# A change to a kernel

A Trainium2 kernel in raw Bass. Each change is traced through the code before it is run; then its result is given, and at the end why.

## The inputs

From the reference program:

~~~python
kernel_name = 'mk_adj_ffn_d4_adj_r2_a8bc15'
~~~

The reference program's inputs, by name, type and shape:

~~~text
x: float32 [1354, 128]
adj: float32 [1354, 1354]
L0_gnn_W1: float32 [64, 128]
L0_gnn_W2: float32 [64, 64]
L0_gnn_W3: float32 [64, 128]
L0_gnn_U1: float32 [2, 128, 128]
L0_gnn_U2: float32 [2, 128, 128]
L0_gnn_ln_g: float32 [128]
L0_gnn_ln_b: float32 [128]
L0_ffn_router_w: float32 [8, 128]
L0_ffn_w1: float32 [8, 128, 128]
L0_ffn_b1: float32 [8, 128]
L0_ffn_w2: float32 [8, 128, 128]
L0_ffn_b2: float32 [8, 128]
L1_gnn_W: float32 [128, 128]
L1_gnn_a: float32 [64, 1]
L1_gnn_gamma: float32 [128]
L1_gnn_beta: float32 [128]
L1_ffn_sW1: float32 [128, 128]
L1_ffn_sb1: float32 [128]
L1_ffn_sW2: float32 [128, 128]
L1_ffn_sb2: float32 [128]
L1_ffn_sW3: float32 [128, 128]
L1_ffn_sb3: float32 [128]
L1_ffn_eW1: float32 [4, 128, 128]
L1_ffn_eb1: float32 [4, 128]
L1_ffn_eW2: float32 [4, 128, 64]
L1_ffn_eb2: float32 [4, 64]
L1_ffn_eW3: float32 [4, 64, 128]
L1_ffn_eb3: float32 [4, 128]
L1_ffn_gW: float32 [128, 4]
L1_ffn_gb: float32 [4]
L2_gnn_W: float32 [128, 128]
L2_gnn_b: float32 [128]
L2_gnn_S: float32 [256]
L2_ffn_gamma: float32 [128]
L2_ffn_beta: float32 [128]
L2_ffn_Wr: float32 [128, 8]
L2_ffn_br: float32 [8]
L2_ffn_W1: float32 [8, 128, 256]
L2_ffn_b1: float32 [8, 256]
L2_ffn_W2: float32 [8, 256, 128]
L2_ffn_b2: float32 [8, 128]
L3_gnn_Wqkv: float32 [128, 384]
L3_gnn_bqkv: float32 [384]
L3_gnn_Wout: float32 [128, 128]
L3_gnn_bout: float32 [128]
L3_gnn_graph_bias: float32 [1, 1, 1]
L3_ffn_Wg: float32 [8, 128]
L3_ffn_bg: float32 [8]
L3_ffn_W1: float32 [8, 512, 128]
L3_ffn_b1: float32 [8, 512]
L3_ffn_W2: float32 [8, 128, 512]
L3_ffn_b2: float32 [8, 128]
~~~

## The kernel

This version passes the check below. Parts that the changes do not touch are left out, as marked.

~~~python
import math
from contextlib import ExitStack
import concourse.bass as bass
from concourse import mybir
F32 = mybir.dt.float32
ALU = mybir.AluOpType
ACT = mybir.ActivationFunctionType
AX = mybir.AxisListType
P = 128
N = 1354
T = (N + P - 1) // P
NP = T * P
# ... lines 13 to 20 left out
TOP_P = 0.9
STEPS = 2
SEGMENTS, SELECT_ROUNDS, HALVINGS = (11, 8), (4, 3), (0, 4)
# ... lines 24 to 28 left out
        self.ps = ctx.enter_context(nc.psum_tensor("psum", [P, 8, BANK], F32))
        def sb(name, shape):
            return ctx.enter_context(nc.sbuf_tensor(name, shape, F32))
# ... lines 32 to 39 left out
    def sems(self, *names):
        return [self.sem(n) for n in names]
# ... lines 42 to 49 left out
        self.nc, self.engine, self.sem, self.count = nc, engine, sem, 0
    def link(self, ins):
        self.mark(ins)
        self.engine.wait_ge(self.sem, self.count)
    def mark(self, ins):
        self.count += 1
        ins.then_inc(self.sem, 1)
def per_node(column):
    return column.unsqueeze(2).broadcast_to([P, T, P])
def over_tiles(row, width=P):
# ... lines 60 to 77 left out
def turn_tiles(pe, core, src, turned, first_bank=0):
# ... lines 79 to 84 left out
def layernorm_stage(core, name, affine=None, prefetch=None):
# ... lines 86 to 89 left out
        def sb(n, shape):
            return ctx.enter_context(nc.sbuf_tensor(f"{name}_{n}", shape, F32))
        centred, square = sb("centred", [P, by_dve, P]), sb("square", [P, T, P])
        total, neg_mean, sums, var, root, rstd, t1, shift = [sb(f"stat{i}", [P, T]) for i in range(8)]
# ... lines 94 to 183 left out
    LOGITS, OUT = 7, 4
    def __init__(self, core, ctx, name, experts, wr, bias, b_out, comb, second_softmax, add_n, extra, feats):
        self.core, self.nc, self.experts, self.cols = core, core.nc, experts, experts + extra
        self.comb, self.second_softmax, self.add_n, self.extra, self.feats = comb, second_softmax, add_n, extra, feats
        def sb(n, shape):
            return ctx.enter_context(core.nc.sbuf_tensor(f"{name}_{n}", shape, F32))
# ... lines 190 to 239 left out
        nc, core, comb, experts, cols = self.nc, self.core, self.comb, self.experts, self.cols
# ... lines 241 to 244 left out
        chain = self.chain = Chain(nc, dve, self.steps)
# ... lines 246 to 262 left out
        chain.link(nc.vector.scalar_tensor_tensor(out=lg2[:], in0=eq1[:], scalar=-1e30, in1=lg[:],
                                                  op0=ALU.mult, op1=ALU.add))
# ... lines 265 to 285 left out
def ffn_stage(core, name, affine, router_inputs, experts, parts, func, w1, b1, w2, comb, feats):
# ... lines 287 to 289 left out
    with ExitStack() as ctx:
        def sb(n, shape):
            return ctx.enter_context(nc.sbuf_tensor(f"{name}_{n}", shape, F32))
# ... lines 293 to 306 left out
        with nc.Block() as block:
# ... lines 308 to 357 left out
            def _(dve):
                router.choose(dve)
                router.add_biases(dve)
                for e in range(experts):
                    for g, (a, b) in enumerate(GROUPS):
# ... lines 363 to 368 left out
                        for t in range(a, b):
                            add = nc.vector.scalar_tensor_tensor(
# ... lines 371 to 373 left out
def deep_ffn_stage(core, name, router_inputs, experts, w1, b1, w2, b2, w3, comb, feats):
    nc = core.nc
    with ExitStack() as ctx:
        def sb(n, shape):
            return ctx.enter_context(nc.sbuf_tensor(f"{name}_{n}", shape, F32))
# ... lines 379 to 386 left out
        order = [(1, 0)]
# ... lines 388 to 395 left out
        with nc.Block() as block:
# ... lines 397 to 459 left out
            def _(dve):
                router.choose(dve)
                router.add_biases(dve)
                for e in range(experts):
                    for g, (a, b) in enumerate(GROUPS):
# ... lines 465 to 470 left out
                        for t in range(a, b):
                            add = nc.vector.scalar_tensor_tensor(
# ... lines 473 to 480 left out
        self.heads, self.count = heads, heads * T
# ... lines 482 to 501 left out
class Mixing:
    TURN, OUT = 3, 6
    def __init__(self, core, ctx, name, items, values, width, out, out_width, source=None):
        nc = self.nc = core.nc
        self.core, self.items, self.values, self.width = core, items, values, width
# ... lines 507 to 512 left out
         *self.kept) = core.sems(*[f"{name}_{s}" for s in ("probs_ready", "turned", "out_made", "out_read",
                                                           "kept0", "kept1", "kept2")])
# ... lines 515 to 597 left out
def row_attention(core, h, layer, out):
# ... lines 599 to 608 left out
    with ExitStack() as ctx:
        def sb(n, shape):
            return ctx.enter_context(nc.sbuf_tensor(f"{name}_{n}", shape, F32))
# ... lines 612 to 618 left out
        probs = sb("probs", [P, probs_slots, NP])
        turned_probs = sb("turned_probs", [P, turned_slots, NP])
        row_max, neg_src, top, neg_max, sums, inv = [sb(n, [P, T * heads]) for n in (
            "row_max", "neg_src", "top", "neg_max", "sums", "inv")]
# ... lines 623 to 657 left out
        with nc.Block() as block:
# ... lines 659 to 746 left out
            def _(act):
# ... lines 748 to 779 left out
                for k in range(len(items) + (4 if columns else 1)):
                    if k < len(items):
# ... lines 782 to 786 left out
                        nc.scalar.activation(probs[:, k % probs_slots, 0:N], masked[:, k % masked_slots, :], ACT.Exp,
                                             bias=neg_max[:, k:k + 1], scale=1.0 - slope,
                                             accum_out=sums[:, k:k + 1]).then_inc(exp_made, 1)
# ... lines 790 to 803 left out
            def _(dve):
# ... lines 805 to 852 left out
                def invert(t):
                    ks = slice(t * heads, (t + 1) * heads)
                    dve.wait_ge(exp_made, heads * (t + 1))
                    nc.vector.reciprocal(inv[:, ks], sums[:, ks]).then_inc(inv_made, 1)
# ... lines 857 to 877 left out
                for g, (a, b) in enumerate(GROUPS):
                    dve.wait_ge(node_made, g + 1)
                    y = core.banks(g, 1, (b - a) * P).rearrange("p (t c) -> p t c", c=P)
                    if layer == 2:
                        rep = bias_rep[:].unsqueeze(1).broadcast_to([P, b - a, P])
                        ins = nc.vector.tensor_tensor(ht[:, a:b, :], y, rep, ALU.add)
                    else:
                        ins = nc.vector.tensor_copy(ht[:, a:b, :], y)
# ... lines 886 to 903 left out
def gat_norm_stage(core, name, out, gain_dram, shift_dram):
    nc = core.nc
    with ExitStack() as ctx:
        def sb(n, shape):
            return ctx.enter_context(nc.sbuf_tensor(f"{name}_{n}", shape, F32))
        centred, square, stats = sb("centred", [P, T, P]), sb("square", [P, T, P]), sb("stats", [P, 6, T])
        gain, shift = sb("gain", [P, P]), sb("shift", [P, P])
        steps, loaded, var_ready, root_ready, n_ready = core.sems(
# ... lines 912 to 930 left out
def gat_sigmoid_stage(core, name, out):
    nc = core.nc
    steps, exp_ready = core.sems(*[f"{name}_{s}" for s in ("steps", "exp_ready")])
# ... lines 934 to 957 left out
        self.order = [(p, i, g) for p in range(pairs) for i in range(2) for g in range(3)]
# ... lines 959 to 970 left out
def masked_attention(core, h):
# ... lines 972 to 974 left out
    last = N - (T - 1) * P
# ... lines 976 to 984 left out
    with ExitStack() as ctx:
        def sb(n, shape):
            return ctx.enter_context(nc.sbuf_tensor(f"{name}_{n}", shape, F32))
# ... lines 988 to 992 left out
        masked, probs = sb("masked", [P, slots, N]), sb("probs", [P, slots, NP])
        turned_probs = sb("turned_probs", [P, turned_slots, blocks, P])
        neg_max, sums, inv = [sb(n, [P, T * heads]) for n in ("neg_max", "sums", "inv")]
        mixed, inv_rep = sb("mixed", [P, 2, P]), sb("inv_rep", [P, 2, P])
        b = h["g3_b"]
        (loaded, adj_in0, adj_in1, adj_in2, made, v_made, q_kept, k_kept, v_kept, small, edge_made, bias_made, scored,
         maxed, exp_made, turned, kept_act, kept_dve, inv_made, inv_spread, mixed_made, cleared, x_added) = core.sems(
# ... lines 1000 to 1019 left out
        with nc.Block() as block:
# ... lines 1021 to 1026 left out
            def _(pe):
# ... lines 1028 to 1052 left out
                def turn(u):
                    k, g, n = item(u), u[2], units.at[u]
                    if n >= 2:
                        before = units.order[n - 2]
# ... lines 1057 to 1096 left out
            def keep(engine, copy, u, kept):
# ... lines 1098 to 1111 left out
            def _(act):
# ... lines 1113 to 1123 left out
                for p in range(1, pairs + 3):
                    if p <= pairs:
                        for k in (2 * p - 2, 2 * p - 1):
# ... lines 1127 to 1130 left out
                            nc.scalar.activation(probs[:, k % slots, 0:N], masked[:, k % slots, :], ACT.Exp,
                                                 bias=neg_max[:, k:k + 1], scale=-1.0,
                                                 accum_out=sums[:, k:k + 1]).then_inc(exp_made, 1)
# ... lines 1134 to 1140 left out
            def _(dve):
# ... lines 1142 to 1144 left out
                nc.vector.memset(probs[:, :, N:NP], 0.0).then_inc(cleared, 1)
# ... lines 1146 to 1167 left out
                for g, (a, e) in enumerate(GROUPS):
                    dve.wait_ge(v_made, g + 1)
                    y = core.banks(6 + g % 2, 1, (e - a) * P).rearrange("p (t c) -> p t c", c=P)
                    rep = v_bias[:].unsqueeze(1).broadcast_to([P, e - a, P])
                    nc.vector.tensor_tensor(v[:, a:e, :], y, rep, ALU.add).then_inc(v_kept, 1)
                nc.vector.tensor_tensor(core.x[:], core.x[:], over_tiles(o_bias[:]), ALU.add).then_inc(x_added, 1)
                for p in range(pairs + 4):
# ... lines 1175 to 1180 left out
                    if p >= 3 and p % 2 == 1 and (p - 3) // 2 < T:
                        t = (p - 3) // 2
                        dve.wait_ge(exp_made, heads * (t + 1))
                        nc.vector.reciprocal(inv[:, t * heads:(t + 1) * heads],
                                             sums[:, t * heads:(t + 1) * heads]).then_inc(inv_made, 1)
                        dve.wait_ge(inv_made, t + 1)
# ... lines 1187 to 1191 left out
                    if p >= 4 and p % 2 == 0 and (p - 4) // 2 < T:
                        t = (p - 4) // 2
                        raw, rep = units.at[2 * t + 2, 0, 2], units.at[2 * t + 2, 1, 2]
                        dve.wait_ge(kept_act, units.kept_before(raw, units.by_act))
                        dve.wait_ge(kept_dve, units.kept_before(rep, units.by_dve))
# ... lines 1197 to 1217 left out
def scores_stage(core, name, feats, w, probs, sums):
# ... lines 1219 to 1222 left out
    with ExitStack() as ctx:
        def sb(n, shape, dtype=F32):
            return ctx.enter_context(nc.sbuf_tensor(f"{name}_{n}", shape, dtype))
# ... lines 1226 to 1230 left out
        loaded, low_made, q_made, k_made, low_kept, q_parts, k_parts, rests, stacked, scored, maxed, negated, done = core.sems(
            *[f"{name}_{s}" for s in ("loaded", "low_made", "q_made", "k_made", "low_kept", "q_parts", "k_parts",
                                      "rests", "stacked", "scored", "maxed", "negated", "done")])
        with nc.Block() as block:
# ... lines 1235 to 1264 left out
            def _(act):
# ... lines 1266 to 1276 left out
                for t in range(T):
                    act.wait_ge(negated, t + 2)
                    nc.scalar.activation(probs[:, t, 0:N], probs[:, t, 0:N], ACT.Exp, bias=neg_max[:, t:t + 1],
                                         accum_out=sums[:, t:t + 1]).then_inc(done, 1)
            @block.vector
            def _(dve):
                nc.vector.memset(zeros[:], 0.0).then_inc(negated, 1)
                dve.wait_ge(k_parts, 1)
                nc.vector.tensor_tensor(rest_k[:], core.banks(3, 3, NP), k12[:], ALU.subtract).then_inc(rests, 1)
                nc.vector.tensor_copy(k31[upper, :], k12[upper, :]).then_inc(stacked, 1)
                dve.wait_ge(q_parts, 1)
                nc.vector.tensor_tensor(rest_q[:], core.banks(0, 3, NP), q1[:], ALU.subtract).then_inc(rests, 1)
                nc.vector.tensor_copy(q13[lower, :], q1[lower, :]).then_inc(stacked, 1)
                dve.wait_ge(k_parts, 2)
                nc.vector.tensor_tensor(k31[lower, :], rest_k[lower, :], k2[lower, :],
                                        ALU.subtract).then_inc(stacked, 1)
# ... lines 1293 to 1296 left out
                nc.vector.tensor_tensor(q13[upper, :], rest_q[upper, :], q2[upper, :],
                                        ALU.subtract).then_inc(stacked, 1)
                dve.wait_ge(negated, 1)
                for t in range(T):
                    dve.wait_ge(scored, t + 1)
                    nc.vector.tensor_tensor_reduce(probs[:, t, 0:N], core.banks(3 * (t % 2), 3, N), zeros[:], 1.0,
                                                   -3e38, ALU.add, ALU.max, row_max[:, t:t + 1]).then_inc(maxed, 1)
# ... lines 1304 to 1309 stand in the diff
    bf16 = mybir.dt.bfloat16
    lower, upper = slice(0, da), slice(da, 2 * da)
    segments = SEGMENTS[0]
    with ExitStack() as ctx:
        def sb(n, shape, dtype=F32):
            return ctx.enter_context(nc.sbuf_tensor(f"{name}_{n}", shape, dtype))
# ... lines 1316 to 1319 left out
        neg_max, tops = sb("neg_max", [P, T]), sb("tops", [P, T, 8 * segments])
        (loaded, low_made, q_made, k_made, low_kept, q_parts, k_parts, rests, stacked, scored, topped, negated, done,
         cand_done, started) = core.sems(
# ... lines 1323 to 1325 left out
        with nc.Block() as block:
# ... lines 1327 to 1356 left out
            def _(act):
# ... lines 1358 to 1368 left out
                for t in range(T):
                    act.wait_ge(negated, t + 1)
                    nc.scalar.activation(probs[:, t, 0:N], core.banks(3 * (t % 2), 3, N), ACT.Exp,
                                         bias=neg_max[:, t:t + 1], accum_out=sums[:, t:t + 1]).then_inc(done, 1)
# ... lines 1373 to 1375 left out
            def _(dve):
                start(started)
                dve.wait_ge(k_parts, 1)
                nc.vector.tensor_tensor(rest_k[:], core.banks(3, 3, NP), k12[:], ALU.subtract).then_inc(rests, 1)
                nc.vector.tensor_copy(k31[upper, :], k12[upper, :]).then_inc(stacked, 1)
                dve.wait_ge(q_parts, 1)
                nc.vector.tensor_tensor(rest_q[:], core.banks(0, 3, NP), q1[:], ALU.subtract).then_inc(rests, 1)
                nc.vector.tensor_copy(q13[lower, :], q1[lower, :]).then_inc(stacked, 1)
                dve.wait_ge(k_parts, 2)
                nc.vector.tensor_tensor(k31[lower, :], rest_k[lower, :], k2[lower, :],
                                        ALU.subtract).then_inc(stacked, 1)
# ... lines 1387 to 1390 left out
                nc.vector.tensor_tensor(q13[upper, :], rest_q[upper, :], q2[upper, :],
                                        ALU.subtract).then_inc(stacked, 1)
                for t in range(T):
                    dve.wait_ge(scored, t + 1)
                    for s in range(segments):
                        width = min(P, N - s * P)
                        ins = nc.vector.max(tops[:, t, 8 * s:8 * s + 8],
                                            core.ps[:, 3 * (t % 2) + s // 4, (s % 4) * P:(s % 4) * P + width])
                    ins.then_inc(topped, 1)
# ... lines 1400 to 1406 stand in the diff
    all_rounds = -(-N // 8)
    last = N - (T - 1) * P
    first_act = T - BY_ACT
    with ExitStack() as ctx:
        def sb(n, shape, dtype=F32):
            return ctx.enter_context(nc.sbuf_tensor(f"{name}_{n}", shape, dtype))
        low, middle, mass, room, flags, unseen, dropped, least = [sb(n, [P, T]) for n in (
            "low", "middle", "mass", "room", "flags", "unseen", "dropped", "least")]
        neg_middle, relu_sum, sign_sum = [sb(n, [P, T]) for n in ("neg_middle", "relu_sum", "sign_sum")]
        ordered, gate, upto, out_of = [sb(n, [P, T, length]) for n in ("ordered", "gate", "upto", "out_of")]
        largest, keep, before = sb("largest", [P, T, 8]), sb("keep", [P, T, 8]), sb("before", [P, T, 9])
# ... lines 1418 to 1425 stand in the diff
            def _(sp):
                run_sp(sp)
            @block.tensor
            def _(pe):
                run_pe(pe, probs_ready)
            @block.scalar
            def _(act):
                def halve(i):
                    act.wait_ge(middle_set, i + 1)
                    for n, t in enumerate(range(first_act, T)):
                        done = 2 * (i * BY_ACT + n)
                        nc.scalar.activation(below[:, t, 0:N], probs[:, t, 0:N], ACT.Relu, bias=neg_middle[:, t:t + 1],
                                             accum_out=relu_sum[:, t:t + 1]).then_inc(summed, 1)
                        if done:
                            act.wait_ge(summed, done)
                        nc.scalar.activation(junk, probs[:, t, 0:N], ACT.Sign, bias=neg_middle[:, t:t + 1],
                                             accum_out=sign_sum[:, t:t + 1]).then_inc(summed, 1)
                run_act(act, halvings, halve)
            @block.vector
            def _(dve):
                chain = Chain(nc, dve, steps)
                chain.mark(nc.vector.memset(any_row[:], 0.0))
                chain.mark(nc.vector.memset(flags[:], 0.0))
                chain.mark(nc.vector.memset(pause[:], 0.0))
# ... lines 1450 to 1454 left out
                if halvings:
                    chain.link(nc.vector.memset(low[:], math.exp(-REACH)))
                    for i in range(halvings):
                        ratio = math.exp(REACH / 2 ** (i + 1))
                        chain.link(nc.vector.tensor_scalar(middle[:], low[:], ratio, None, ALU.mult))
                        nc.vector.tensor_scalar(neg_middle[:, first_act:T], middle[:, first_act:T], -1.0, None,
                                                ALU.mult).then_inc(middle_set, 1)
                        for t in range(first_act):
                            ins = nc.vector.scalar_tensor_tensor(out=below[:, t, 0:N], in0=probs[:, t, 0:N],
                                                                 scalar=middle[:, t:t + 1], in1=probs[:, t, 0:N],
                                                                 op0=ALU.is_gt, op1=ALU.mult,
                                                                 accum_out=mass[:, t:t + 1])
                            (chain.link if t + 1 == first_act else chain.mark)(ins)
                        dve.wait_ge(summed, 2 * BY_ACT * (i + 1))
                        own = slice(first_act, T)
                        chain.link(nc.vector.tensor_scalar(mass[:, own], sign_sum[:, own], 0.5, N / 2,
                                                           ALU.mult, ALU.add))
                        chain.link(nc.vector.tensor_tensor(mass[:, own], mass[:, own], middle[:, own], ALU.mult))
                        chain.link(nc.vector.tensor_tensor(mass[:, own], mass[:, own], relu_sum[:, own], ALU.add))
                        chain.link(nc.vector.tensor_tensor(mass[:], mass[:], room[:], ALU.is_ge))
                        chain.link(nc.vector.tensor_tensor(middle[:], middle[:], mass[:], ALU.mult))
                        chain.link(nc.vector.tensor_tensor(low[:], low[:], middle[:], ALU.max))
                    chain.link(nc.vector.tensor_scalar(middle[:], low[:], math.exp(REACH / 2 ** halvings) * (1 + 1e-5),
                                                       None, ALU.mult))
                    width = N // segments + 1
                    for t in range(T):
                        ins = nc.vector.scalar_tensor_tensor(out=below[:, t, 0:N], in0=probs[:, t, 0:N],
                                                             scalar=middle[:, t:t + 1], in1=probs[:, t, 0:N],
                                                             op0=ALU.is_le, op1=ALU.mult,
                                                             accum_out=mass[:, t:t + 1])
                        (chain.link if t + 1 == T else chain.mark)(ins)
                        if t == 2:
                            between(dve)
                    for t in range(T):
                        for s in range(segments):
                            chain.mark(nc.vector.max(cand[:, t, 8 * s:8 * s + 8],
# ... lines 1491 to 1555 stand in the diff
                            nc.vector.tensor_copy(pause[:, 1:2], pause[:, 0:1]).then_inc(general, 1)
                            at[0] += 2
# ... lines 1558 to 1598 stand in the diff
    with ExitStack() as ctx:
        def sb(n, shape, stack=ctx):
            return stack.enter_context(nc.sbuf_tensor(f"g0_{n}", shape, F32))
        x1 = sb("x1", [P, T, P + 1])
        z = x1[:, :, 0:P]
        with ExitStack() as inner:
            xa, xf = sb("xa", [P, T, P + 1], inner), sb("xf", [P, T, P + 1], inner)
            xaf = sb("xaf", [P, NP], inner)
            probs, sums, thr = sb("probs", [P, T, NP], inner), sb("sums", [P, T], inner), sb("thr", [P, T], inner)
            cand = sb("cand", [P, T, 8 * SEGMENTS[0]], inner)
            w = {"w1": h["g0_w1"], "w2": h["g0_w2"], "w3": h["g0_w3"]}
            def start(started):
                nc.vector.memset(x1[:, :, P:P + 1], 1.0).then_inc(started, 1)
                nc.vector.memset(xa[:, :, P:P + 1], 1.0).then_inc(started, 1)
                nc.vector.memset(probs[:, :, N:NP], 0.0).then_inc(started, 1)
                nc.vector.tensor_copy(x1[:, :, 0:P], core.n[:]).then_inc(started, 1)
            first_scores_stage(core, "g0l0", core.nf, w, probs, sums, cand, start)
            def turn_probs(pe, t, probs_ready, turned, kept):
                pe.wait_ge(probs_ready, t + 1)
                wait(pe, kept, t)
                for j in range(T):
                    mm = nc.tensor.transpose(core.ps[:, TURN + j // 4, (j % 4) * P:(j % 4 + 1) * P],
                                             probs[:, t, j * P:(j + 1) * P], core.ident[:])
                mm.then_inc(turned, 1)
            def mix(pe, t, below, values, kept, taken, mixed):
# ... lines 1624 to 1631 stand in the diff
                wait(act, mixed, t - 1)
# ... lines 1633 to 1638 stand in the diff
                    def turn_back(t):
                        g = t // 4
                        pe.wait_ge(taken, t + 1)
                        mm = nc.tensor.transpose(core.ps[:, g, (t - 4 * g) * P:(t - 4 * g + 1) * P], xa[:, t, 0:P],
                                                 core.ident[:])
                        if t + 1 in (4, 8, T):
                            mm.then_inc(back, 1)
                    for t in range(T + 2):
                        if t < T:
                            turn_probs(pe, t, probs_ready, turned, kept)
                        if 1 <= t <= T:
                            mix(pe, t - 1, below, x1, kept, taken, mixed)
                        if t >= 2:
                            turn_back(t - 2)
                def run_act(act, halvings, halve):
                    def take(t):
                        act.wait_ge(inv_made, t + 1)
                        nc.scalar.activation(xa[:, t, 0:P], core.ps[:, OUT + t % 2, 0:P], ACT.Copy,
                                             scale=inv[:, t:t + 1]).then_inc(taken, 1)
                        if t + 1 in (5, 9, T):
                            g = t // 4 - (t + 1 < T)
                            keep_back(g)
                    def keep_back(g):
                        a, c = PCHUNKS[g]
                        act.wait_ge(back, g + 1)
                        nc.scalar.activation(xaf[:, a:a + c], core.ps[:, g, 0:c], ACT.Copy).then_inc(back_kept, 1)
                    for t in range(T + 1):
                        if t < T:
# ... lines 1667 to 1687 stand in the diff
                (turned, kept, mixed, inv_made, taken, loaded, a_in0, a_in1, spread, spread_kept, inv_links_made,
                 xf_made, xf_turned, xf_kept, v_made, v_kept, rest_made, rest_kept) = core.sems(*[f"g0p1_{s}" for s in (
                     "turned", "kept", "mixed", "inv_made", "taken", "loaded", "a_in0", "a_in1", "spread",
                     "spread_kept", "inv_links_made", "xf_made", "xf_turned", "xf_kept", "v_made", "v_kept",
                     "rest_made", "rest_kept")])
                a_in = [a_in0, a_in1]
                def run_sp(sp):
# ... lines 1695 to 1700 left out
                def run_pe(pe, probs_ready):
# ... lines 1702 to 1707 left out
                    def over_links(n, t):
                        k = n * T + t
                        values = x1[:] if n == 0 else xf[:, :, 0:P]
                        width = P + 1 - n
# ... lines 1712 to 1716 left out
                        nc.tensor.matmul(o, core.ident[:], values[:, t, :], start=False, stop=True).then_inc(spread, 1)
# ... lines 1718 to 1750 left out
                def run_act(act, halvings, halve):
# ... lines 1752 to 1786 left out
                        nc.scalar.activation(z[:, a:b, :],
                                             core.ps[:, g, 0:(b - a) * P].rearrange("p (t c) -> p t c", c=P),
                                             ACT.Copy).then_inc(rest_kept, 1)
                    for t in range(T):
                        keep_turned(act, t, below, turned, mixed, kept)
# ... lines 1792 to 1801 stand in the diff
                        nc.vector.scalar_tensor_tensor(out=z[:, t, :], in0=core.ps[:, OUT + t % 2, 0:P],
                                                       scalar=inv[:, t:t + 1], in1=z[:, t, :], op0=ALU.mult,
                                                       op1=ALU.add).then_inc(taken, 1)
# ... lines 1805 to 1813 stand in the diff
    nc = core.nc
    loaded, cleared = core.sems("x_loaded", "x_cleared")
    with nc.Block() as block:
        @block.vector
        def _(dve):
            nc.vector.memset(core.x[:, T - 1, :], 0.0).then_inc(cleared, 1)
        @block.sync
        def _(sp):
            full = (T - 1) * P
            sp.dma_start(core.x[:, 0:T - 1, :], x[0:full, :].rearrange("(t p) d -> p t d", p=P)).then_inc(loaded, 16)
            sp.dma_start(core.ident[:], identity).then_inc(loaded, 16)
            sp.wait_ge(cleared, 1)
            sp.dma_start(core.x[0:N - full, T - 1, :], x[full:N, :]).then_inc(loaded, 16)
            sp.wait_ge(loaded, 48)
def store_stage(core, out):
    nc = core.nc
    stored = core.sem("stored")
    with nc.Block() as block:
        @block.sync
        def _(sp):
            full = (T - 1) * P
            sp.dma_start(out[0:full, :].rearrange("(t p) d -> p t d", p=P), core.x[:, 0:T - 1, :]).then_inc(stored, 16)
            sp.dma_start(out[full:N, :], core.x[0:N - full, T - 1, :]).then_inc(stored, 16)
            sp.wait_ge(stored, 32)
def program(nc, h, out, only=None):
    with ExitStack() as ctx:
        core = Core(nc, ctx)
# ... lines 1841 to 1873 left out
def kernel(**inputs):
# ... lines 1875 to 1883 left out
    def second(w):
# ... lines 1885 to 1928 left out
~~~

## The check

Each version is built for the chip and then run in the instruction-level simulator with its race detector on. The run must end, and the outputs must be finite and agree with the reference within bounds. A version can fail by a data race, a semaphore race, a deadlock, NaN or inf, wrong values, a read of memory that it has not written, or a refusal by the build. The simulator fills memory that was never written with NaN and refuses most reads of bytes that still belong to an earlier tile. The race detector takes semaphore waits and drains, with what follows from them, as order. Queue order serves between TensorE's matmuls and transposes, except in the row-tile case below; on another engine it does not order a compute instruction's write after an earlier compute instruction's read, whatever the distance. It also counts as data races, when nothing orders them, two engines on one PSUM bank and 32-partition quadrant, reads included; two matmuls from different row tiles of one tiling mode into one bank and quadrant; and two Pool instructions in which different Q7 cores both read or both write the same 16 partitions, the cores being counted from each operand's start partition. A wait on an engine's compute instruction covers its earlier compute instructions. Most reads of SBUF or PSUM bytes last written under another tensor's name are refused, padding included.

## Change 1, to the kernel above

~~~diff
--- before.py
+++ after.py
@@ -1304,6 +1304,8 @@
                     dve.wait_ge(maxed, t + 1)
                     nc.vector.tensor_scalar(neg_max[:, t:t + 1], row_max[:, t:t + 1], -1.0, None,
                                             ALU.mult).then_inc(negated, 1)
+SEGMENTS, SELECT_ROUNDS, HALVINGS = (11, 8), (4, 3), (0, 4)
+SELECT_PARTS = ([(0, T)], [(0, T)])
 def first_scores_stage(core, name, feats, w, probs, sums, cand, start):
     nc = core.nc
     da = w["w1"].shape[1]
@@ -1400,7 +1402,8 @@
                     dve.wait_ge(topped, t + 1)
                     nc.vector.tensor_reduce(neg_max[:, t:t + 1], tops[:, t, :], AX.X, ALU.max,
                                             negate=True).then_inc(negated, 1)
-def select_stage(core, name, step, probs, sums, cand, below, thr, run_pe, run_act, run_sp, after, between=None):
+def select_stage(core, name, step, probs, sums, cand, below, thr, kept_sum, run_pe, run_act, run_sp,
+                 after, between=None):
     nc = core.nc
     segments, rounds, halvings = SEGMENTS[step], SELECT_ROUNDS[step], HALVINGS[step]
     length = 8 * rounds
@@ -1418,8 +1421,10 @@
         any_row, any_turned, any_block = sb("any_row", [P, 32]), sb("any_turned", [P, 32]), sb("any_block", [P, 1])
         ties, count = sb("ties", [P, T, 8]), sb("count", [P, T])
         open_rows, pause = sb("open_rows", [P, 1], mybir.dt.int32), sb("pause", [P, 2])
-        steps, middle_set, summed, probs_ready, general, copied, marked = core.sems(*[f"{name}_{s}" for s in (
-            "steps", "middle_set", "summed", "probs_ready", "general", "copied", "marked")])
+        steps, middle_set, summed, probs_ready, marked = core.sems(*[f"{name}_{s}" for s in (
+            "steps", "middle_set", "summed", "probs_ready", "marked")])
+        general, copied = [core.sems(*[f"{name}_{s}{i}" for i in range(len(SELECT_PARTS[step]))])
+                           for s in ("general", "copied")]
         junk = core.banks(5, 3, N)
         with nc.Block() as block:
             @block.sync
@@ -1491,65 +1496,17 @@
                                                      below[:, t, s * width:min(N, (s + 1) * width)]))
                     chain.link(nc.vector.tensor_tensor(mass[:], mass[:], sums[:], ALU.subtract))
                     chain.link(nc.vector.tensor_tensor(room[:], room[:], mass[:], ALU.add))
-                seen = cand[:, :, 0:8 * segments]
-                eighth = seen.rearrange("p t (s e) -> p t s e", e=8)[:, :, :, 7]
-                chain.link(nc.vector.tensor_reduce(unseen[:], eighth, AX.X, ALU.max))
-                for r in range(rounds):
-                    part = slice(8 * r, 8 * r + 8)
-                    for t in range(T):
-                        ins = nc.vector.max(ordered[:, t, part], seen[:, t, :])
-                        (chain.link if t + 1 == T else chain.mark)(ins)
-                    if r + 1 < rounds:
-                        for t in range(T):
-                            ins = nc.vector.match_replace(seen[:, t, :], ordered[:, t, part], seen[:, t, :], -1.0)
-                            (chain.link if t + 1 == T else chain.mark)(ins)
-                def flat(x):
-                    return x[:].rearrange("p t c -> p (t c)")
-                rep = room[:].unsqueeze(2).broadcast_to([P, T, length])
-                chain.link(nc.vector.tensor_tensor_scan(flat(upto), flat(gate), flat(ordered), 0.0, ALU.mult, ALU.add))
-                chain.link(nc.vector.tensor_tensor(out_of[:], upto[:], ordered[:], ALU.subtract))
-                chain.link(nc.vector.tensor_tensor(out_of[:], out_of[:], rep, ALU.is_ge))
-                chain.link(nc.vector.tensor_tensor(flags[:], upto[:, :, length - 1], room[:], ALU.is_lt))
-                chain.link(nc.vector.scalar_tensor_tensor(out=upto[:], in0=out_of[:], scalar=8.0, in1=ordered[:],
-                                                          op0=ALU.mult, op1=ALU.max))
-                chain.link(nc.vector.tensor_reduce(thr[:], upto[:], AX.X, ALU.min))
-                if halvings:
-                    wide = thr[:].unsqueeze(2)
-                    chain.link(nc.vector.tensor_tensor(ordered[:], ordered[:], wide.broadcast_to([P, T, length]),
-                                                       ALU.is_equal))
-                    chain.link(nc.vector.tensor_tensor(out_of[:], ordered[:], out_of[:], ALU.is_gt))
-                    chain.link(nc.vector.tensor_reduce(count[:], out_of[:], AX.X, ALU.add))
-                    chain.mark(nc.vector.tensor_scalar(dropped[:], count[:], 8.0, None, ALU.is_gt))
-                    chain.link(nc.vector.tensor_tensor(ties[:], ties[:], count[:].unsqueeze(2).broadcast_to([P, T, 8]),
-                                                       ALU.is_lt))
-                    chain.link(nc.vector.tensor_tensor(ties[:], ties[:], wide.broadcast_to([P, T, 8]), ALU.mult))
-                    chain.link(nc.vector.tensor_tensor(flags[:], flags[:], dropped[:], ALU.max))
-                    chain.link(nc.vector.tensor_tensor(dropped[:], thr[:], unseen[:], ALU.is_le))
-                else:
-                    chain.link(nc.vector.tensor_tensor(out_of[:], out_of[:], ordered[:], ALU.mult))
-                    chain.link(nc.vector.tensor_reduce(dropped[:], out_of[:], AX.X, ALU.max))
-                    chain.link(nc.vector.tensor_tensor(dropped[:], dropped[:], unseen[:], ALU.max))
-                    chain.link(nc.vector.tensor_tensor(dropped[:], thr[:], dropped[:], ALU.is_le))
-                chain.mark(nc.vector.tensor_scalar(least[:], thr[:], 2.0, None, ALU.is_ge))
-                chain.link(nc.vector.tensor_tensor(flags[:], flags[:], dropped[:], ALU.max))
-                chain.link(nc.vector.tensor_tensor(flags[:], flags[:], least[:], ALU.max))
-                chain.mark(nc.vector.tensor_reduce(any_row[:, 0:1], flags[:, 0:T - 1], AX.X, ALU.max))
-                chain.link(nc.vector.tensor_copy(any_row[0:last, 1:2], flags[0:last, T - 1:T]))
-                chain.link(nc.vector.tensor_tensor(any_row[:, 0:1], any_row[:, 0:1], any_row[:, 1:2], ALU.max))
-                chain.link(nc.vector.transpose(any_turned[:], any_row[:]))
-                chain.link(nc.vector.reduce_max(any_block[:], any_turned[:], AX.X))
-                chain.link(nc.vector.tensor_copy(open_rows[:], any_block[:]))
-                still_open = [dve.value_load(open_rows[q:q + 1, 0:1], min_val=0, max_val=1) for q in range(0, P, 32)]
-                with dve.If(sum(still_open[1:], still_open[0]) > 0):
-                    nc.vector.tensor_scalar(room[:], sums[:], TOP_P, None, ALU.mult).then_inc(copied, 1)
-                    nc.vector.memset(before[:], 0.0).then_inc(copied, 1)
-                    nc.vector.memset(thr[:], -1.0).then_inc(copied, 1)
-                    for t in range(T):
+                def take_all(dve, a, b, general, copied):
+                    own, tiles = slice(a, b), b - a
+                    nc.vector.tensor_scalar(room[:, own], sums[:, own], TOP_P, None, ALU.mult).then_inc(copied, 1)
+                    nc.vector.memset(before[:, own, :], 0.0).then_inc(copied, 1)
+                    nc.vector.memset(thr[:, own], -1.0).then_inc(copied, 1)
+                    for t in range(a, b):
                         nc.vector.tensor_copy(below[:, t, :], probs[:, t, :]).then_inc(copied, 1)
-                    dve.wait_ge(copied, T + 3)
+                    dve.wait_ge(copied, tiles + 3)
                     with dve.Fori(0, all_rounds) as i:
                         at = [0]
-                        per_round = 2 * T + 2 + 2 * 11
+                        per_round = 2 * tiles + 2 + 2 * 11
                         def link(ins):
                             ins.then_inc(general, 1)
                             dve.wait_ge(general, i * per_round + at[0] + 1)
@@ -1558,41 +1515,97 @@
                         def mark(ins):
                             ins.then_inc(general, 1)
                             at[0] += 1
-                        for t in range(T):
-                            (link if t + 1 == T else mark)(nc.vector.max(largest[:, t, :], below[:, t, :]))
-                        link(nc.vector.tensor_copy(before[:, :, 0:1], before[:, :, 8:9]))
+                        for t in range(a, b):
+                            (link if t + 1 == b else mark)(nc.vector.max(largest[:, t, :], below[:, t, :]))
+                        link(nc.vector.tensor_copy(before[:, own, 0:1], before[:, own, 8:9]))
                         for e in range(8):
-                            link(nc.vector.tensor_tensor(before[:, :, e + 1:e + 2], before[:, :, e:e + 1],
-                                                         largest[:, :, e:e + 1], ALU.add))
-                        wide = room[:].unsqueeze(2).broadcast_to([P, T, 8])
-                        link(nc.vector.tensor_tensor(keep[:], before[:, :, 0:8], wide, ALU.is_lt))
-                        link(nc.vector.tensor_tensor(largest[:], largest[:], keep[:], ALU.mult))
-                        for t in range(T):
-                            (link if t + 1 == T else mark)(
+                            link(nc.vector.tensor_tensor(before[:, own, e + 1:e + 2], before[:, own, e:e + 1],
+                                                         largest[:, own, e:e + 1], ALU.add))
+                        wide = room[:, own].unsqueeze(2).broadcast_to([P, tiles, 8])
+                        link(nc.vector.tensor_tensor(keep[:, own, :], before[:, own, 0:8], wide, ALU.is_lt))
+                        link(nc.vector.tensor_tensor(largest[:, own, :], largest[:, own, :], keep[:, own, :], ALU.mult))
+                        for t in range(a, b):
+                            (link if t + 1 == b else mark)(
                                 nc.vector.match_replace(below[:, t, :], largest[:, t, :], below[:, t, :], 0.0))
                         assert at[0] == per_round
-                    for t in range(T):
+                    for t in range(a, b):
                         nc.vector.tensor_tensor(probs[:, t, 0:N], probs[:, t, 0:N], below[:, t, 0:N],
                                                 ALU.subtract).then_inc(copied, 1)
-                    dve.wait_ge(copied, 2 * T + 3)
-                def mark(t):
+                    dve.wait_ge(copied, 2 * tiles + 3)
+                def mark_ties(t):
                     nc.vector.match_replace(below[:, 2 + t % (T - 2), 0:N], ties[:, t, :], probs[:, t, 0:N],
                                             2.0).then_inc(marked, 1)
                 def clear(t):
                     if halvings:
                         if t == 0:
-                            mark(0)
+                            mark_ties(0)
                         if t + 1 < T:
                             wait(dve, probs_ready, t + 3 - T)
-                            mark(t + 1)
+                            mark_ties(t + 1)
                         dve.wait_ge(marked, t + 1)
                         kept, compare = below[:, 2 + t % (T - 2), 0:N], ALU.is_gt
                     else:
                         kept, compare = probs[:, t, 0:N], ALU.is_ge
                     nc.vector.scalar_tensor_tensor(out=probs[:, t, 0:N], in0=kept, scalar=thr[:, t:t + 1],
-                                                   in1=probs[:, t, 0:N], op0=compare,
-                                                   op1=ALU.mult).then_inc(probs_ready, 1)
-                after(dve, clear)
+                                                   in1=probs[:, t, 0:N], op0=compare, op1=ALU.mult,
+                                                   accum_out=kept_sum[:, t:t + 1]).then_inc(probs_ready, 1)
+                for part, (a, b) in enumerate(SELECT_PARTS[step]):
+                    own, tiles = slice(a, b), b - a
+                    seen = cand[:, own, 0:8 * segments]
+                    eighth = seen.rearrange("p t (s e) -> p t s e", e=8)[:, :, :, 7]
+                    chain.link(nc.vector.tensor_reduce(unseen[:, own], eighth, AX.X, ALU.max))
+                    for r in range(rounds):
+                        eight = slice(8 * r, 8 * r + 8)
+                        for t in range(a, b):
+                            ins = nc.vector.max(ordered[:, t, eight], cand[:, t, 0:8 * segments])
+                            (chain.link if t + 1 == b else chain.mark)(ins)
+                        if r + 1 < rounds:
+                            for t in range(a, b):
+                                ins = nc.vector.match_replace(cand[:, t, 0:8 * segments], ordered[:, t, eight],
+                                                              cand[:, t, 0:8 * segments], -1.0)
+                                (chain.link if t + 1 == b else chain.mark)(ins)
+                    def flat(x):
+                        return x[:, own, :].rearrange("p t c -> p (t c)")
+                    def wide(column, width):
+                        return column[:, own].unsqueeze(2).broadcast_to([P, tiles, width])
+                    order, up, out = ordered[:, own, :], upto[:, own, :], out_of[:, own, :]
+                    chain.link(nc.vector.tensor_tensor_scan(flat(upto), flat(gate), flat(ordered), 0.0, ALU.mult,
+                                                            ALU.add))
+                    chain.link(nc.vector.tensor_tensor(out, up, order, ALU.subtract))
+                    chain.link(nc.vector.tensor_tensor(out, out, wide(room, length), ALU.is_ge))
+                    chain.link(nc.vector.tensor_tensor(flags[:, own], up[:, :, length - 1], room[:, own], ALU.is_lt))
+                    chain.link(nc.vector.scalar_tensor_tensor(out=up, in0=out, scalar=8.0, in1=order, op0=ALU.mult,
+                                                              op1=ALU.max))
+                    chain.link(nc.vector.tensor_reduce(thr[:, own], up, AX.X, ALU.min))
+                    if halvings:
+                        chain.link(nc.vector.tensor_tensor(order, order, wide(thr, length), ALU.is_equal))
+                        chain.link(nc.vector.tensor_tensor(out, order, out, ALU.is_gt))
+                        chain.link(nc.vector.tensor_reduce(count[:, own], out, AX.X, ALU.add))
+                        chain.mark(nc.vector.tensor_scalar(dropped[:, own], count[:, own], 8.0, None, ALU.is_gt))
+                        chain.link(nc.vector.tensor_tensor(ties[:, own, :], ties[:, own, :], wide(count, 8), ALU.is_lt))
+                        chain.link(nc.vector.tensor_tensor(ties[:, own, :], ties[:, own, :], wide(thr, 8), ALU.mult))
+                        chain.link(nc.vector.tensor_tensor(flags[:, own], flags[:, own], dropped[:, own], ALU.max))
+                        chain.link(nc.vector.tensor_tensor(dropped[:, own], thr[:, own], unseen[:, own], ALU.is_le))
+                    else:
+                        chain.link(nc.vector.tensor_tensor(out, out, order, ALU.mult))
+                        chain.link(nc.vector.tensor_reduce(dropped[:, own], out, AX.X, ALU.max))
+                        chain.link(nc.vector.tensor_tensor(dropped[:, own], dropped[:, own], unseen[:, own], ALU.max))
+                        chain.link(nc.vector.tensor_tensor(dropped[:, own], thr[:, own], dropped[:, own], ALU.is_le))
+                    chain.mark(nc.vector.tensor_scalar(least[:, own], thr[:, own], 2.0, None, ALU.is_ge))
+                    chain.link(nc.vector.tensor_tensor(flags[:, own], flags[:, own], dropped[:, own], ALU.max))
+                    chain.link(nc.vector.tensor_tensor(flags[:, own], flags[:, own], least[:, own], ALU.max))
+                    full = min(b, T - 1)
+                    chain.link(nc.vector.tensor_reduce(any_row[:, 0:1], flags[:, a:full], AX.X, ALU.max))
+                    if b == T:
+                        chain.link(nc.vector.tensor_copy(any_row[0:last, 1:2], flags[0:last, T - 1:T]))
+                        chain.link(nc.vector.tensor_tensor(any_row[:, 0:1], any_row[:, 0:1], any_row[:, 1:2], ALU.max))
+                    chain.link(nc.vector.transpose(any_turned[:], any_row[:]))
+                    chain.link(nc.vector.reduce_max(any_block[:], any_turned[:], AX.X))
+                    chain.link(nc.vector.tensor_copy(open_rows[:], any_block[:]))
+                    still_open = [dve.value_load(open_rows[q:q + 1, 0:1], min_val=0, max_val=1) for q in range(0, P, 32)]
+                    with dve.If(sum(still_open[1:], still_open[0]) > 0):
+                        take_all(dve, a, b, general[part], copied[part])
+                    after(dve, clear, a, b, probs_ready)
 def propagation_layer(core, h):
     nc = core.nc
     TURN, OUT = 3, 6
@@ -1624,8 +1637,8 @@
                 pe.wait_ge(kept, t + 1)
                 wait(pe, taken, t - 1)
                 for j in range(T):
-                    mm = nc.tensor.matmul(core.ps[:, OUT + t % 2, 0:P + 1], below[:, t % 2, j * P:(j + 1) * P],
-                                          values[:, j, :], start=(j == 0), stop=(j == T - 1))
+                    mm = nc.tensor.matmul(core.ps[:, OUT + t % 2, 0:P], below[:, t % 2, j * P:(j + 1) * P],
+                                          values[:, j, 0:P], start=(j == 0), stop=(j == T - 1))
                 mm.then_inc(mixed, 1)
             def keep_turned(act, t, below, turned, mixed, kept):
                 act.wait_ge(turned, t + 1)
@@ -1633,6 +1646,7 @@
                 nc.scalar.activation(below[:, t % 2, :], core.banks(TURN, 3, NP), ACT.Copy).then_inc(kept, 1)
             with ExitStack() as second:
                 below, inv = sb("below0", [P, T, NP], second), sb("inv0", [P, T], second)
+                kept_sum = sb("kept_sum0", [P, T], second)
                 turned, kept, mixed, inv_made, taken, back, back_kept = core.sems(*[f"g0p0_{s}" for s in (
                     "turned", "kept", "mixed", "inv_made", "taken", "back", "back_kept")])
                 def run_pe(pe, probs_ready):
@@ -1653,6 +1667,7 @@
                 def run_act(act, halvings, halve):
                     def take(t):
                         act.wait_ge(inv_made, t + 1)
+                        act.wait_ge(mixed, t + 1)
                         nc.scalar.activation(xa[:, t, 0:P], core.ps[:, OUT + t % 2, 0:P], ACT.Copy,
                                              scale=inv[:, t:t + 1]).then_inc(taken, 1)
                         if t + 1 in (5, 9, T):
@@ -1667,21 +1682,21 @@
                             keep_turned(act, t, below, turned, mixed, kept)
                         if t >= 1:
                             take(t - 1)
-                def after(dve, clear):
-                    def invert(t):
-                        dve.wait_ge(mixed, t + 1)
-                        nc.vector.reciprocal(inv[:, t:t + 1], core.ps[:, OUT + t % 2, P:P + 1]).then_inc(inv_made, 1)
-                    for t in range(T + 3):
-                        if t < T:
+                def after(dve, clear, a, b, probs_ready):
+                    for t in range(a, b + 1):
+                        if t < b:
                             clear(t)
-                        if t >= 3:
-                            invert(t - 3)
-                select_stage(core, "g0p0", 0, probs, sums, cand, below, thr, run_pe, run_act, lambda sp: None, after)
+                        if t > a:
+                            dve.wait_ge(probs_ready, t)
+                            nc.vector.reciprocal(inv[:, t - 1:t], kept_sum[:, t - 1:t]).then_inc(inv_made, 1)
+                select_stage(core, "g0p0", 0, probs, sums, cand, below, thr, kept_sum, run_pe, run_act, lambda sp: None,
+                             after)
             core.recycle()
             scores_stage(core, "g0l1", xaf, w, probs, sums)
             with ExitStack() as second:
                 below, inv, inv_links = (sb("below1", [P, T, NP], second), sb("inv1", [P, T], second),
                                          sb("inv_links", [P, T], second))
+                kept_sum = sb("kept_sum1", [P, T], second)
                 u1, u2 = sb("u1", [P, 2, P], second), sb("u2", [P, 2, P], second)
                 block_in, xff2 = sb("adj_t", [P, 2, T, P], second), sb("xff2", [P, NP], second)
                 xff1 = core.nf
@@ -1792,10 +1807,9 @@
                 def between(dve):
                     dve.wait_ge(spread_kept, T)
                     nc.vector.reciprocal(inv_links[:], xf[:, :, P]).then_inc(inv_links_made, 1)
-                def after(dve, clear):
+                def after(dve, clear, a, b, probs_ready):
                     def add(t):
                         dve.wait_ge(mixed, t + 1)
-                        nc.vector.reciprocal(inv[:, t:t + 1], core.ps[:, OUT + t % 2, P:P + 1]).then_inc(inv_made, 1)
                         dve.wait_ge(inv_made, t + 1)
                         if t == 0:
                             dve.wait_ge(rest_kept, 3)
@@ -1805,9 +1819,13 @@
                     for t in range(T + 3):
                         if t < T:
                             clear(t)
+                        if 1 <= t <= T:
+                            dve.wait_ge(probs_ready, t)
+                            nc.vector.reciprocal(inv[:, t - 1:t], kept_sum[:, t - 1:t]).then_inc(inv_made, 1)
                         if t >= 3:
                             add(t - 3)
-                select_stage(core, "g0p1", 1, probs, sums, cand, below, thr, run_pe, run_act, run_sp, after, between)
+                select_stage(core, "g0p1", 1, probs, sums, cand, below, thr, kept_sum, run_pe, run_act, run_sp, after,
+                             between)
             core.recycle()
         gat_norm_stage(core, "g0n", z, h["g0_gain"], h["g0_shift"])
 def load_stage(core, x, identity):
~~~

### Trace

1. Hunks in order.
 - Module level: `SEGMENTS, SELECT_ROUNDS, HALVINGS` restated, `SELECT_PARTS` added with one part `(0, T)` per step.
 - `select_stage` gains the argument `kept_sum`.
 - Semaphores `general` and `copied` become lists with one entry per part.
 - The selection body is cut by `own = slice(a, b)`. The general path moves into `take_all`, and `mark(t)` becomes `mark_ties`.
 - `clear` gains `accum_out=kept_sum[:, t:t + 1]`, and `after` gets `a, b, probs_ready`.
 - `mix` writes 128 columns of banks 6 and 7 instead of 129.
 - Step 0: `kept_sum0` added, `take` waits on `mixed`, and the reciprocal reads `kept_sum`.
 - Step 1: `kept_sum1` added, and the reciprocal moves out of `add`.

2. Constants. N = 1354 gives T = 11 and NP = 1408. The restated tuples equal the earlier ones. The single part has a = 0, b = 11, tiles = 11, so every `own = slice(a, b)` spans the whole tile axis, and the loop body and `after` each run once per step.

3. Do the semaphore lists fit their uses? `[core.sems(...) for s in ("general", "copied")]` gives two lists, unpacked as `general, copied`. The call passes `general[part], copied[part]`, and inside `take_all` the parameters shadow the lists with single semaphores. The inner comprehension sees `s`, because it is nested in the outer one. The names "general0" and "copied0" are distinct.

4. Counts in `take_all`. `copied` receives 3 + 11 = 14, and the wait is for `tiles + 3` = 14. Each round issues 11 maxima, 1 copy, 8 additions, 2 tensor_tensor ops and 11 match_replace, which is 33. Against that, `per_round = 2 * tiles + 2 + 2 * 11` is 46, and the assert stands. The printed old text has the same formula, so the missing 13 need a source. The diff leaves a gap between `dve.wait_ge(general, ...)` and `def mark(ins)`, where line 1556 reads `nc.vector.tensor_copy(pause[:, 1:2], pause[:, 0:1]).then_inc(general, 1)` and then `at[0] += 2`. Each link therefore counts 2 and each mark 1.

5. The sum again with that rule. Links: last max 1, copy 1, additions 8, tensor_tensor 2, last match_replace 1, so 13 links or 26. Marks: 10 + 10 = 20. The total is 46, equal to `per_round`. After the loop, 11 subtractions bring `copied` to 25 = `2 * tiles + 3`. The suspected mismatch is gone.

6. Name capture. `mark` in `take_all` is local to the loop body, and `clear` calls `mark_ties`. `wide` is a view inside `take_all` and a function in the part loop, in separate scopes. `flat(x)` applied to handles takes `x[:, own, :]`, while `order, up, out` are views used directly as views. Each use matches its kind.

7. Selection chain. `max` writes `ordered[:, t, eight]` from `cand[:, t, 0:8 * segments]` and links at t = 10. `match_replace` then rewrites `cand` and links at t = 10. The scan follows a linked max. In the halving branch `dropped` is only marked, but the next two ops link on `ties` and so cover it before `flags` reads it. `least` is marked, and the following link on `flags` covers it before its use. `any_row[:, 0:1]` is now linked. `full` = 10, and since b == T the last tile adds its rows `0:last`, with last = 1354 - 1280 = 74. This is the same arithmetic as before the change.

8. Is `after` placed outside the If? It is aligned with `with dve.If(...)`, so it runs on both paths. `take_all` ends with a wait on all of its subtractions, so `clear` reads finished `probs`. With `thr` = -1 every surviving value passes the comparison.

9. What does `kept_sum` contain? At step 0 each element is (probs >= thr) * probs, and at step 1 it is (below > thr) * probs, over columns 0:1354. The printed `mass` code uses this same accumulator form (`is_gt`/`is_le`, `mult`) as a sum. The old divisor was the product with a ones column over 1408 rows, where the pad is zero. The two agree up to rounding. Scalar and tensors all start at partition 0, so no operands start in different quadrants.

10. Same-engine read after write. The Trainium skill's VectorE page warns that a [P,1] statistic is stale to a following op without a semaphore. Step 0, t = 0: `clear(0)` raises `probs_ready` to 1 and no reciprocal is issued. At t = 1: `clear(1)`, then `dve.wait_ge(probs_ready, 1)` and a read of column 0. At t = 6 the wait is 6 and column 5 is read. At t = 11 there is no clear, the wait is 11 and column 10 is read. Only in-order VectorE clears increment this semaphore, so value t means clears 0 to t-1. Every `kept_sum` column is written under its own name before its one read.

11. Step 0, ScalarE. The reciprocal no longer waits on `mixed`, so `inv_made` says nothing about banks 6 and 7. Could `take` read bank 6 while the matmuls write it? `act.wait_ge(mixed, t + 1)` was added before the activation. Tile 0: `mixed` >= 1, read bank 6. Tile 5: `mixed` >= 6, read bank 7. PE reuses a bank for tile t after `wait(pe, taken, t - 1)`, meaning take(t-2) is done. VectorE no longer touches those banks at this step.

12. Deadlock at step 0. PE trip t: transpose t, mix t-1, turn_back t-2. ScalarE trip t: keep t, take t-1. take(4) at trip 5 needs `mixed` 5, from PE trip 5, which needs `kept` 5 from keep(4) and `taken` >= 3, that is take(2). keep_back(0) then needs `back` 1 from turn_back(3), also in PE trip 5, needing take(3). VectorE waits for neither engine, so the chain moves forward.

13. Step 1. `add(t)` keeps `dve.wait_ge(mixed, t + 1)` before reading bank 6 + t % 2 and `inv_made` t + 1 before reading `inv`. Loop trip 3: clear(3), wait `probs_ready` 3, reciprocal of column 2 (`inv_made` 3), then add(0) needing 1. Trip 11: column 10, add(8). Trips 12 and 13: the guard `1 <= t <= T` stops further reciprocals, and add(9), add(10) find 11. Of `run_act` and `run_pe` some lines are left out. The total of `inv_made` stays 11.

14. Tie slots. clear(8) issues mark_ties(9) into slot 2, read earlier by clear(0), with the helper's argument 0. clear(7) had waited for `marked` 8, that is mark_ties(7), issued after clear(5). A wait on an engine's compute instruction covers its earlier compute instructions, so clear(0)'s read is ordered.

15. `mix` writes columns 0:P, and both printed readers take 0:P, so column P is read by nothing printed. The ones column of `x1` still serves `over_links`, with width P + 1. Growth in SBUF is 44 bytes per partition at each step, too small to sum.

16. Weighing. No fault was found. The riskiest new access is step 0's ScalarE read of banks 6 and 7, once guarded through `inv_made`, now closed by `act.wait_ge(mixed, t + 1)`. Second is the `kept_sum` read, closed by `dve.wait_ge(probs_ready, t)`. The forecast is that the version passes.

Verdict before the run: it passes the check (chance of passing: 90 in 100).

### Result

The version passed the check. It also gave the right result on a Trainium2 chip.

## Why change 1 passed

A near version failed with a data race:

~~~text
PsumBankConflict: PSUM bank conflict (core 0): Activation READ(psum) and the earlier PE WRITE(psum) both use PSUM bank 6, partitions 0-31, and nothing orders them: the earlier instruction is PE instruction #146 and engine Activation is only synchronized with PE instructions through #141.
Prior Instruction I-578 :  PE Matmult out=[dt.float32@psum_set+3072:[[4096, 128], [1, 128]]] in=[dt.float32@g0_x1_set+516:[[1419, 128], [1, 128]], dt.float32@g0_below0_set+512:[[15488, 128], [1, 128]]] start_tensor_calc=False stop_tensor_calc=False tile_size=(128, 128) tile_position=(0, 0) 
[cut]
~~~

From that version to this one:

~~~diff
--- before.py
+++ after.py
@@ -1668,4 +1668,5 @@
                     def take(t):
                         act.wait_ge(inv_made, t + 1)
+                        act.wait_ge(mixed, t + 1)
                         nc.scalar.activation(xa[:, t, 0:P], core.ps[:, OUT + t % 2, 0:P], ACT.Copy,
                                              scale=inv[:, t:t + 1]).then_inc(taken, 1)
~~~

In step 0 the reciprocal used to follow `dve.wait_ge(mixed, t + 1)` and read column P of the matmul's own bank, so `inv_made` also told ScalarE that the product was complete. The change takes the divisor from `kept_sum`, filled by `accum_out=kept_sum[:, t:t + 1]` in `clear`. Now `inv_made` follows only VectorE's clears and says nothing about PE. The line that restores the order is `act.wait_ge(mixed, t + 1)` in `take`; `mixed` is raised by the last matmul of the tile.

The near version lacks exactly that line. Its message names a PE write at `psum_set+3072`, the start of bank 6, with `g0_x1_set+516` and `g0_below0_set+512`. These are the operands of matmul j = 4 of an even tile (516 = 4 * 129 and 512 = 4 * 128), neither first nor last. Activation was synchronized only through PE #141, and the matmul is #146. The reading instruction is cut off, but it is likely `take`, the only printed step 0 activation that reads bank 6. The rule comes from the message and the PSUM page of the Trainium skill: two engines on one bank and quadrant need a semaphore between them. Step 1 needs no such line in ScalarE, because `add` on VectorE still waits on `mixed` itself. The chip run of this version was right; the near version on a chip is not run.

The trace in hindsight. The forecast was right. Step 11 decided it: it saw that `inv_made` no longer covers banks 6 and 7 and closed the read with the added wait on `mixed`, which is the line the near version lacks. The recounts hold: 13 links at 2 plus 20 marks at 1 give 46, `copied` reaches 14 and then 25, and `last` is 74. Step 5 rested on the link rule, of which the diff prints the first lines and the kernel listing the last two. Steps 11 and 14 took the left-out helper `wait` at its evident meaning, and step 13 noted left-out lines of step 1. The result settles that the checker finds no fault behind these lines. Whether the data ever enters the `take_all` branch is not shown.

To carry over. When a value read from a matmul's PSUM bank is replaced by one computed elsewhere, check every engine whose wait on that value's semaphore also implied that the matmul was finished, and see that what it waits for still implies this, as the wait on the matmul's own semaphore does here.
